# A change to a kernel

A Trainium2 kernel in raw Bass. Each change is traced through the code before it is run; then its result is given, and at the end why.

## The inputs

The reference program's inputs, by name, type and shape:

~~~text
L0_attn_hidden_states: float32 [2, 1024, 256]
L0_attn_Wqkv_w: float32 [4096, 256]
L0_attn_Wqkv_b: float32 [4096]
L0_attn_lambda_q1: float32 [128]
L0_attn_lambda_k1: float32 [128]
L0_attn_lambda_q2: float32 [128]
L0_attn_lambda_k2: float32 [128]
L0_attn_subln_w: float32 [256]
L0_attn_out_w: float32 [256, 2048]
L0_attn_out_b: float32 [256]
L0_ffn_W1: float32 [1024, 256]
L0_ffn_W2: float32 [256, 1024]
L0_ffn_W3: float32 [1024, 256]
L1_attn_Wq: float32 [256, 256]
L1_attn_bq: float32 [256]
L1_attn_Wk: float32 [256, 256]
L1_attn_bk: float32 [256]
L1_attn_Wv: float32 [256, 256]
L1_attn_bv: float32 [256]
L1_attn_Wo: float32 [256, 256]
L1_attn_bo: float32 [256]
L1_ffn_w12: float32 [8, 256, 256]
L1_ffn_w3: float32 [8, 256, 128]
L1_ffn_router_w: float32 [8, 256]
L1_ffn_expert_bias: float32 [8]
L1_ffn_sw1: float32 [1024, 256]
L1_ffn_sw2: float32 [1024, 256]
L1_ffn_sw3: float32 [256, 1024]
~~~

## The kernel

This version passes the check below. Parts that the changes do not touch are left out, as marked.

~~~python
from contextlib import ExitStack
import numpy as np
import concourse.bass as bass
from concourse import mybir
F32 = mybir.dt.float32
F32R = mybir.dt.float32r
BF16 = mybir.dt.bfloat16
ACT = mybir.ActivationFunctionType
ALU = mybir.AluOpType
AX = mybir.AxisListType
P = 128
B, T, HID = 2, 1024, 256
NT = T // P
KC = HID // P
HALF = 512
# ... lines 16 to 23 left out
UNITS0 = 12
SPLIT_STEPS = (8, 9, 10, 11)
# ... lines 26 to 34 stand in the diff
CH_F0, CH_SHARED, CH_ROUTED = 8, 8, 8
EXPERTS = 8
# ... lines 37 to 42 left out
def program(nc, d, ctx):
    def sem(name):
        return ctx.enter_context(nc.semaphore(name))
    def sb(name, shape, dt=F32, scope=ctx):
        return scope.enter_context(nc.sbuf_tensor(name, shape, dt))
    ps = [ctx.enter_context(nc.psum_tensor(f"ps{i}", [P, 2 * HALF], F32)) for i in range(4)]
    ring = [ps[0][:, 0:HALF], ps[0][:, HALF:], ps[1][:, 0:HALF], ps[1][:, HALF:]]
    xt_bank = [ps[2][:, 0:HALF], ps[2][:, HALF:], ps[3][:, 0:HALF], ps[3][:, HALF:]]
    X = sb("X", [P, NT, HID])
# ... lines 52 to 59 stand in the diff
    bb = sb("bb", [P, 4])
    rsel = sb("rsel", [P, 32])
    rbias = sb("rbias", [P, EXPERTS])
    first = sb("first", [P, EXPERTS])
# ... lines 64 to 73 left out
    with ExitStack() as s:
        mask_raw = sb("mask_raw", [P, P], F32, s)
# ... lines 76 to 85 left out
    with ExitStack() as s:
# ... lines 87 to 96 left out
        with ExitStack() as r:
            ramp = sb("ramp", [HEADS1, T], F32, r)
            ramp_hl = sb("ramp_hl", [HEADS1, 2, T], F32R, r)
            ones = sb("ones", [HEADS1, T], F32, r)
            zeros = sb("zeros", [2, T], F32, r)
        E1 = [sb(f"E1_{i}", [P, T], F32, s) for i in range(2)]
        E2 = [sb(f"E2_{i}", [P, T], F32, s) for i in range(2)]
        PT_h = [sb(f"PT_h{i}", [P, T], F32R, s) for i in range(2)]
        PT_l = [sb(f"PT_l{i}", [P, T], F32R, s) for i in range(2)]
# ... lines 106 to 113 left out
        On = [sb(f"On{i}", [P, 2, E0], F32, s) for i in range(2)]
        OT_h = [sb(f"OT_h{i}", [P, 4, P], F32R, s) for i in range(2)]
# ... lines 116 to 121 stand in the diff
    Wv_l = sb("Wv_l", [P, 2, KC, HID], F32R, s)
    Rw_raw = sb("Rw_raw", [P, KC, P], F32, s)
    Rw_h = sb("Rw_h", [P, KC, P], F32R, s)
    Rw_l = sb("Rw_l", [P, KC, P], F32R, s)
    Fw_raw = [sb(f"Fw_raw{i}", [P, FFN_COLS], F32, s) for i in range(2)]
    Wb_raw = sb("Wb_raw", [P, KC, 4 * P], F32, s)
# ... lines 128 to 137 stand in the diff
        LG = Hf[0]
        sc = sb("sc", [P, NT, EXPERTS], F32, s)
        sel = sb("sel", [P, NT, EXPERTS], F32, s)
        ta = sb("ta", [P, NT, EXPERTS], F32, s)
        tb = sb("tb", [P, NT, EXPERTS], F32, s)
        comb_oh = sb("comb_oh", [P, 2, NT, EXPERTS], F32, s)
        comb, oh = comb_oh[:, 0], comb_oh[:, 1]
        tm = sb("tm", [P, NT], F32, s)
# ... lines 146 to 160 stand in the diff
    w2_in = sem("w2_in")
    x_in = sem("x_in")
# ... lines 163 to 173 left out
    pre_dve = sem("pre_dve")
# ... lines 175 to 243 left out
    filled = sem("filled")
# ... lines 245 to 251 left out
    rows_ready = sem("rows_ready")
    rows_out = sem("rows_out")
# ... lines 254 to 260 stand in the diff
    nm_both = sem("nm_both")
    nm_hi = sem("nm_hi")
    nm_lo = sem("nm_lo")
    nt_ps = sem("nt_ps")
    n_done = sem("n_done")
    t_ready = sem("t_ready")
    t_used = sem("t_used")
    pv1_done = sem("pv1_done")
    ots_done = [sem("ots_done0"), sem("ots_done1")]
# ... lines 270 to 280 left out
    def tile(i, n=P):
# ... lines 282 to 288 stand in the diff
        return ps[2 if alone and t % 2 else 3][:, HALF:]
    def root_cols(a, half):
        return a.rearrange("p (h t) -> p h t", h=2)[:, :, tile(half, NT // 2)]
    def v_bank(t):
        return ps[3 - t % 2][:, HALF:HALF + E0]
# ... lines 294 to 300 left out
    def out0(s, late):
# ... lines 302 to 304 left out
        if not NT <= s < NT + NT // 2:
# ... lines 306 to 325 stand in the diff
                body(q, False)
        else:
            body(0, False)
        body(n - 1, True)
# ... lines 330 to 336 stand in the diff
        return kb, max(half, kb * P), half + HALF
    LN_B = 4 * NT
    UNITS_IT = UNITS0 + NT
# ... lines 340 to 345 stand in the diff
        def load_wa(g):
            sp.dma_start(Wa_raw[:], d["wa"][g]).then_inc(wa_in, 16)
        def load_ba(g):
            sp.dma_start(ba[:], d["ba"][g]).then_inc(ba_in, 16)
# ... lines 350 to 369 stand in the diff
            sp.dma_start(Fw_raw[j % 2][:, 0:2 * KC * P], d["fa"][c]).then_inc(fw_in[j % 2], 16)
# ... lines 371 to 373 left out
        sp.dma_start(w2a[:], d["w2"]).then_inc(w2_in, 16)
# ... lines 375 to 377 left out
        for t, src in ((ident, "ident"), (mask_raw, "mask"), (bb, "bb"), (rsel, "rsel"), (subln, "subln")):
            sp.dma_start(t[:], d[src]).then_inc(const_in, 16)
        for t, src in ((rows_bc, "rows"), (lam_in, "lam"), (rbias, "rbias"), (first, "first")):
            sp.dma_start(t[:], d[src].partition_broadcast(P)).then_inc(const_in, 16)
# ... lines 382 to 386 left out
        for r in range(2):
            sp.dma_start(d["krows"][:, r], ones[:]).then_inc(rows_out, 16)
        sp.dma_start(d["krows"][:, 2:4], ramp_hl[:].bitcast(F32)).then_inc(rows_out, 16)
        sp.dma_start(d["qrows"][0:2], zeros[:]).then_inc(rows_out, 16)
        sp.dma_start(d["qrows"][2:4], ones[0:2]).then_inc(rows_out, 16)
        sp.wait_ge(w2_out, 16)
        sp.wait_ge(rows_out, 80)
        with sp.Fori(0, B) as b:
# ... lines 395 to 407 left out
            sp.dma_start(Wv_raw[:], d["wvo"]).then_inc(wv_in, 16)
            sp.dma_start(Rw_raw[:], d["rw"]).then_inc(rw_in, 16)
            sp.dma_start(Wb_raw[:], d["wb"]).then_inc(wb_in, 16)
# ... lines 411 to 416 left out
            for c in range(2, CH_SHARED):
                if c == QUAD:
# ... lines 419 to 421 left out
                    for e in range(EXPERTS):
                        src = d["combs"].rearrange("(t e) p -> e t p", e=EXPERTS)[e]
                        sp.dma_start(comb_bc[:, e], src.partition_broadcast(P)).then_inc(comb_in, 16)
# ... lines 425 to 429 left out
            for q in range(STORES):
                sp.wait_ge(ln_done, LN_B * b + LN_B - NT + (q + 1) * (NT // STORES))
                t = slice(q * (NT // STORES), (q + 1) * (NT // STORES))
                sp.dma_start(d["out"][b].rearrange("(t p) n -> p t n", p=P)[:, t], X[:, t]).then_inc(out_done, 16)
        sp.wait_ge(out_done, 16 * STORES * B + 1)
    @block.tensor
    def _(pe):
# ... lines 437 to 485 left out
        def attn0_group(b, g, out, last):
# ... lines 487 to 495 left out
            def scores(n):
# ... lines 497 to 501 left out
                for m in range(2):
                    if n >= 1:
                        pe.wait_ge(exp_done[m], STEPS0 * it + n)
# ... lines 505 to 511 stand in the diff
                i = n % NT
                if n < NT:
                    pe.wait_ge(v_lo, NT * it + n + 1)
                pe.wait_ge(pt_lo, STEPS0 * it + n + 1)
                if n >= 1:
                    pe.wait_ge(o_done, STEPS0 * it + n)
                for kb in range(i + 1):
                    mm = pass3(pe, ps[3][:, 0:E0], PT_h[n % 2][:, tile(kb)], PT_l[n % 2][:, tile(kb)], V_h[:, kb, :], V_l[:, kb, :],
                               kb == 0, kb == i)
                mm.then_inc(pv_done, 1)
            def transpose_p(n):
# ... lines 523 to 527 left out
                for kb in range(n % NT + 1):
# ... lines 529 to 620 left out
                mm = pass3(pe, ring[n % 2], Wb_h[:, c, w], Wb_l[:, c, w], XT_h[:, c, x], XT_l[:, c, x], c == 0, c == KC - 1)
            mm.then_inc(u_mm, 1)
# ... lines 623 to 638 stand in the diff
            for i in range(4):
                mm = nc.tensor.transpose(ps[3][:, tile(i)], nmax1_cols[:, 4 * h + i, :].bitcast(F32), ident[:])
# ... lines 641 to 667 stand in the diff
                for half in range(2):
                    pe.wait_ge(ots_done[half], H + 2)
                for t in range(NT):
                    mm = nc.tensor.matmul(ps[3][:, HALF + tile(t, 32).start:HALF + tile(t, 32).stop], OTs[:, tile(t)], rsel[:],
                                          start=True, stop=True)
                mm.then_inc(o_ps, 1)
            for kind, n in slot1(h):
                if kind == "a":
                    score_piece(b, h + 1, n)
                elif kind == "t":
                    score_piece_t(n)
                elif kind == "n":
# ... lines 680 to 690 stand in the diff
                for c in range(KC):
                    for r in range(2):
                        mm = nc.tensor.transpose(xt_bank[j][:, c * 2 * P + r * P:c * 2 * P + (r + 1) * P],
                                                 O1[:, 2 * j + r, tile(c)], ident[:])
# ... lines 695 to 716 left out
        def router_weights(b):
            pe.wait_ge(rt_dve, R_B * b + R_B)
            nc.tensor.transpose(ps[0][:, 0:P], comb_oh[:].rearrange("p a t e -> p (a t e)"), ident[:]).then_inc(ct_ps, 1)
        for h in range(2):
            transpose_x(0, 0, h)
        pe.wait_ge(pre_dve, 8)
# ... lines 723 to 727 left out
        with pe.Fori(0, B) as b:
# ... lines 729 to 732 left out
            pe.wait_ge(pre_dve, 13)
# ... lines 734 to 741 left out
            for kind, n in FIRST1:
# ... lines 743 to 747 left out
                elif kind == "V":
                    values1(b, n)
                elif kind == "a":
                    if n == PIECES1 - 1:
                        pe.wait_ge(o_zero, b + 1)
                        pe.wait_ge(v1_done, NT * b + NT)
# ... lines 754 to 760 stand in the diff
            ffn(b, 1, CH_F0, CH_SHARED + CH_ROUTED)
            for h in range(2):
                transpose_x(b + 1, 0, h)
    @block.scalar
    def _(act):
        def x_parts(b, k, h):
            for j in (2 * h, 2 * h + 1):
                act.wait_ge(xt_ps, LN_B // 2 * b + 4 * k + j + 1)
                nc.scalar.copy(XT_h[:, :, tile(j, 2 * P)], xt_bank[j].rearrange("p (c n) -> p c n", c=KC)).then_inc(xt_hi, 1)
# ... lines 770 to 772 left out
        def split_wa(it, i):
            if i == 0:
                act.wait_ge(wa_in, 16 * it + 16)
                q = slice(2 * D0, UNITS0 // 2 * D0)
# ... lines 777 to 779 left out
            nc.scalar.copy(Wa_h[part], Wa_raw[part]).then_inc(wa_hi, 1)
# ... lines 781 to 784 left out
        def take0(it, u):
            if u < UNITS0:
                act.wait_ge(pj_mm, UNITS_IT * it + u + 1)
                dst = K_h[:, u // 2, tile(u % 2, HALF)] if u < 4 else \
                    Q_h[:, (u - 4) // 4, (u - 4) // 2 % 2, tile(u % 2, HALF)]
                nc.scalar.activation(dst, ring[u % 4], ACT.Identity, bias=ba[:, u // 2:u // 2 + 1]).then_inc(pj_hi, 1)
        def out_root(it, half):
            act.wait_ge(or_var, 2 * it + half + 1)
            nc.scalar.activation(root_cols(orms[:, 1], half), root_cols(orms[:, 0], half), ACT.Sqrt).then_inc(or_act, 1)
        def out_high(it, t, alone=False):
# ... lines 795 to 797 left out
            nc.scalar.copy(OT_h[t % 2][:], out_bank(t, alone).rearrange("p (c n) -> p c n", c=4)).then_inc(ot_hi, 1)
        def attn0_group(b, g, out, last):
# ... lines 800 to 804 left out
            def high(n):
# ... lines 806 to 809 left out
                nc.scalar.copy(PT_h[n % 2][:, 0:w], ps[2][:, 0:w]).then_inc(pt_hi, 1)
            def squares(n):
                act.wait_ge(o_done, STEPS0 * it + n + 1)
                act.wait_ge(sq_done, STEPS0 * it + n + 1)
                nc.scalar.activation(sq_junk[:].unsqueeze(1), O[:, n % NT, bass.ds(g % 2 * 2 + n // NT, 1), :], ACT.Square,
                                     accum_out=ssq[:, bass.ds(g % 2 * STEPS0 + n, 1)]).then_inc(sq_done, 1)
            for s in range(STEPS0):
# ... lines 817 to 821 left out
                for m, e in ((0, E1[s % 2]), (1, E2[s % 2])):
# ... lines 823 to 825 left out
                    nc.scalar.activation(e[:, 0:w], ps[m][:, 0:w], ACT.Exp, bias=nmax[:, s % 4, m:m + 1],
                                         accum_out=lsum[:, s % 4, m:m + 1]).then_inc(exp_done[m], 1)
                for t in v_tiles(s):
                    act.wait_ge(pj_dve, UNITS_IT * it + UNITS0 + t + 1)
                    nc.scalar.copy(V_h[:, t, :], O[:, t, bass.ds(g % 2 * 2 + 1, 1), :]).then_inc(v_hi, 1)
# ... lines 831 to 837 left out
            for kind, n in tail0(last):
# ... lines 839 to 848 left out
                elif kind == "v":
                    if n == STEPS0 - 2:
# ... lines 851 to 853 left out
                        nc.scalar.copy(Wo_h[:], Wo_raw[:]).then_inc(wo_hi, 1)
# ... lines 855 to 865 left out
        def ffn_split(b, c, j):
            cc = b * CHUNKS + c
            act.wait_ge(fw_in[j % 2], b * (CHUNKS * 16) + (c + (2 - j % 2)) * 16)
            nc.scalar.copy(Fw_h[j][:], Fw_raw[j % 2][:]).then_inc(fw_hi, 1)
        def ffn(b, c0, chunks, routed_from):
            def body(q, last, routed=False):
                for j in range(QUAD):
# ... lines 873 to 877 left out
                    for h in range(2):
                        act.wait_ge(gate_mm, 2 * cc + h + 1)
                        act.wait_ge(gu_used, 2 * cc + h + 1)
                        nc.scalar.activation(silu_g[h][:], ps[2 + h][:, 0:HALF], ACT.Silu).then_inc(silu_done, 1)
                        if routed:
                            act.wait_ge(hm_done, 2 * (b * EXPERTS + (c - (CH_F0 + CH_SHARED))) + h + 1)
                        else:
                            act.wait_ge(gu_used, 2 * cc + h + 3)
                        nc.scalar.copy(H_h[j % 2][:, tile(h, HALF)], Hf[j % 2][:, tile(h, HALF)]).then_inc(h_hi, 1)
            if routed_from is None:
                quads(act, chunks // QUAD, body)
            else:
                with act.Fori(0, (routed_from - c0) // QUAD) as q:
                    body(q, False)
                for q in range((routed_from - c0) // QUAD, chunks // QUAD):
                    body(q, q == chunks // QUAD - 1, True)
        def split_wb(it):
            act.wait_ge(wb_in, 16 * it + 16)
            nc.scalar.copy(Wb_h[:], Wb_raw[:]).then_inc(wb_hi, 1)
        def project1(b, n):
            r, h = unit1(n)
            act.wait_ge(u_mm, 8 * b + n + 1)
            nc.scalar.activation(QK_h[:, r, tile(h, HALF)], ring[n % 2], ACT.Identity, bias=bb[:, r:r + 1]).then_inc(u_hi, 1)
        def max_rows(b, h, half):
            rows = slice(h % 2 * SLOT1 + MAX_ROW, h % 2 * SLOT1 + MAX_ROW + 2)
            act.wait_ge(nt_ps, 2 * (HEADS1 * b + h) + half + 1)
            nc.scalar.copy(QS[rows, h // 2 % PAIRS1, tile(half, HALF)], ps[3][rows, 0:HALF]).then_inc(n_done, 1)
        def attn1_head(b, h):
            H = HEADS1 * b + h
# ... lines 907 to 916 stand in the diff
                elif kind == "c" and n == 0:
                    act.wait_ge(pv1_done, 3 * H + 1 + 3)
                    nc.scalar.copy(OTs[:, 0:HALF], ps[2][:, 0:HALF]).then_inc(ots_done[0], 1)
        def attn1_out(b):
            for j in range(NT // 2):
                act.wait_ge(o1t_ps, 4 * b + j + 1)
                nc.scalar.copy(O1T_h[:, :, tile(j, 2 * P)],
                               xt_bank[j].rearrange("p (c n) -> p c n", c=KC)).then_inc(o1t_hi, 1)
        def router(b):
            act.wait_ge(lg_t, b + 1)
            nc.scalar.activation(ta[:], ps[1][:].rearrange("p (t n) -> p t n", t=NT)[:, :, 0:EXPERTS], ACT.Exp,
                                 scale=-1.0).then_inc(sig_exp, 1)
# ... lines 929 to 937 left out
        act.wait_ge(pre_dve, 13)
        nc.scalar.activation(lam_exp[:], lam_sum[:], ACT.Exp).then_inc(pre_act, 1)
        with act.Fori(0, B) as b:
# ... lines 941 to 952 left out
            nc.scalar.copy(Wv_h[:], Wv_raw[:]).then_inc(wv_hi, 1)
# ... lines 954 to 957 left out
            for kind, n in FIRST1:
                if kind == "U":
# ... lines 960 to 966 stand in the diff
            attn1_out(b)
# ... lines 968 to 978 left out
    def _(dve):
# ... lines 980 to 985 left out
        def residual(b, k, t, y):
            nc.vector.tensor_tensor(X[:, t, :], y, X[:, t, :], ALU.add).then_inc(z_done, 1)
        def stats(b, k, t):
            dve.wait_ge(z_done, LN_B * b + NT * k + t + 1)
            nc.vector.bn_stats(st[:, t, :], X[:, t, :]).then_inc(ln_st, 1)
# ... lines 991 to 1018 left out
        def take0(it, u):
            h, l = (K_h, K_l) if u < 4 else (Q_h, Q_l)
            at = (slice(None), u // 2) if u < 4 else (slice(None), (u - 4) // 4, (u - 4) // 2 % 2)
# ... lines 1022 to 1026 left out
        def out_mean(it, g, half):
            dve.wait_ge(sq_done, STEPS0 * it + (STEPS0 if half else STEPS0 - NT // 2) + 1)
            nc.vector.tensor_scalar(root_cols(orms[:, 0], half), root_cols(ssq[:, bass.ds(g % 2 * STEPS0, STEPS0)], half),
                                    1.0 / E0, EPS, ALU.mult, ALU.add).then_inc(or_var, 1)
        def out_rstd(it, half):
            dve.wait_ge(or_act, 2 * it + half + 1)
            nc.vector.reciprocal(root_cols(orstd[:], half), root_cols(orms[:, 1], half)).then_inc(or_done, 1)
            dve.wait_ge(or_done, 2 * it + half + 1)
# ... lines 1035 to 1045 left out
        def attn0_group(b, g, out, last):
            it = b * GROUPS0 + g
            def project_out(s, late):
                for kind, t in out0(s, late) if out else ():
# ... lines 1050 to 1053 left out
                    else:
                        dve.wait_ge(y_mm, NT * (it - 1) + t + 1)
                        nc.vector.tensor_tensor(X[:, t, :], ring[t % 2 * 2 + 1][:, 0:HID], X[:, t, :],
                                                ALU.add).then_inc(y_added, 1)
# ... lines 1058 to 1069 left out
            def output(n):
                dve.wait_ge(pv_done, STEPS0 * it + n + 1)
                nc.vector.tensor_scalar(O[:, n % NT, bass.ds(g % 2 * 2 + n // NT, 1), :],
                                        ps[3][:, 0:E0].unsqueeze(1), rsum[:, n % 8, 0:1], None,
                                        ALU.mult).then_inc(o_done, 1)
            for s in range(STEPS0):
# ... lines 1076 to 1086 left out
                for m in range(2):
                    dve.wait_ge(s_ready[m], STEPS0 * it + s + 1)
                    nc.vector.tensor_reduce(nmax[:, s % 4, m:m + 1], ps[m][:, 0:(s % NT + 1) * P], AX.X, ALU.max,
                                            negate=True).then_inc(nmax_ready[m], 1)
                for t in v_tiles(s):
                    dve.wait_ge(pj_mm, UNITS_IT * it + UNITS0 + t + 1)
                    nc.vector.tensor_tensor(O[:, t, bass.ds(g % 2 * 2 + 1, 1), :], v_bank(t).unsqueeze(1),
                                            bva[:].unsqueeze(1), ALU.add).then_inc(pj_dve, 1)
# ... lines 1095 to 1123 left out
        def ffn(b, layer, c0, chunks, routed):
            if not routed:
# ... lines 1126 to 1128 left out
                nc.vector.memset(ps[1][:], 0.0).then_inc(y_zero, 1)
                if layer == 1:
                    dve.wait_ge(ct_ps, b + 1)
                    nc.vector.tensor_copy(combT[:], ps[0][0:NT * EXPERTS, 0:P]).then_inc(ct_copy, 1)
                    dve.wait_ge(ct_copy, b + 1)
                    nc.vector.memset(ps[0][:, 0:HALF], 0.0).then_inc(y_zero, 1)
            with dve.Fori(0, chunks // QUAD) as q:
                for j in range(QUAD):
                    c = q * QUAD + (c0 + j)
                    cc = b * CHUNKS + c
                    for h in range(2):
# ... lines 1140 to 1145 left out
                        if routed:
                            dve.wait_ge(gu_used, 2 * cc + h + 3)
                            dve.wait_ge(comb_in, EXPERTS * 16 * b + EXPERTS * 16)
                            nc.vector.tensor_tensor(Hf[j % 2][:, n], Hf[j % 2][:, n],
                                                    comb_bc[:, bass.ds(q * QUAD + j, 1), tile(h, 4)]
                                                    .rearrange("p e t n -> p (e t n)"), ALU.mult).then_inc(hm_done, 1)
        def ffn_out(b, k, c_end):
            def bank(t):
# ... lines 1154 to 1157 left out
            add_norm(b, k, bank, lambda t: ring[t // 2][:, tile(t % 2, HID)])
        def project1(b, n):
            r, h = unit1(n)
            dve.wait_ge(u_hi, 8 * b + n + 1)
            nc.vector.scalar_tensor_tensor(out=QK_l[:, r, tile(h, HALF)], in0=ring[n % 2], scalar=bb[:, r:r + 1],
                                           in1=QK_h[:, r, tile(h, HALF)].bitcast(F32), op0=ALU.add,
                                           op1=ALU.subtract).then_inc(u_lo, 1)
        def row_max(H, k):
# ... lines 1166 to 1173 stand in the diff
            tiles = tile(h, 4)
            dve.wait_ge(a_used, PIECES1 * H + k + 3)
            if h == 1:
                nc.vector.tensor_tensor(nmax1[:, tiles], nmax1_part[:, 0], nmax1_part[:, 1], ALU.min).then_inc(nm_both, 1)
                dve.wait_ge(nm_both, H + 1)
            full = nmax1[:, tiles].unsqueeze(2).to_broadcast([P, 4, 2])
            high, low = (nmax1_cols[:, tiles, MAX_ROW + i::SLOT1] for i in range(2))
            nc.vector.tensor_copy(high, full).then_inc(nm_hi, 1)
            dve.wait_ge(nm_hi, 2 * H + h + 1)
            nc.vector.tensor_tensor(low, full, high.bitcast(F32), ALU.subtract).then_inc(nm_lo, 1)
        def attn1_head(b, h):
            H = HEADS1 * b + h
            def output(h):
                H = HEADS1 * b + h
                summed = ps[3][:, HALF:HALF + NT * 32].rearrange("p (t e) -> p t e", t=NT)
                dve.wait_ge(o_ps, H + 1)
                nc.vector.reciprocal(rsum1[:], summed[:, :, D1]).then_inc(rs1_done, 1)
                dve.wait_ge(rs1_done, H + 1)
                nc.vector.tensor_tensor(O1[:, :, tile(h, D1)], summed[:, :, 0:D1],
                                        rsum1[:].unsqueeze(2).to_broadcast([P, NT, D1]), ALU.mult).then_inc(o1_done, 1)
            for kind, n in slot1(h):
# ... lines 1195 to 1206 stand in the diff
                n = tile(j, 2 * P)
                nc.vector.tensor_tensor(O1T_l[:, :, n], xt_bank[j].rearrange("p (c n) -> p c n", c=KC),
# ... lines 1209 to 1212 left out
        def router(b):
            for h in range(2):
                dve.wait_ge(lg_mm, 2 * b + h + 1)
                nc.vector.tensor_copy(LG[:, tile(h, HALF)], ps[0][:, tile(h, HALF)]).then_inc(lg_copy, 1)
            dve.wait_ge(sig_exp, b + 1)
            done = [0]
            def then(ins):
                done[0] += 1
                ins.then_inc(rt_dve, 1)
                dve.wait_ge(rt_dve, R_B * b + done[0])
# ... lines 1223 to 1245 left out
            assert done[0] == R_B
        dve.wait_ge(w2_in, 32)
        src, dst = w2a, w2b
        for n, h in enumerate((1, 2, 4)):
            v, o = (a[:].rearrange("p (g r h) n -> p g r (h n)", r=2, h=h) for a in (src, dst))
            nc.vector.tensor_tensor(o[:, :, 0], v[:, :, 0], v[:, :, 1], ALU.add).then_inc(pre_dve, 1)
            nc.vector.tensor_tensor(o[:, :, 1], v[:, :, 0], v[:, :, 1], ALU.subtract).then_inc(pre_dve, 1)
            dve.wait_ge(pre_dve, 2 + 2 * n)
            src, dst = dst, src
# ... lines 1255 to 1257 left out
        nc.vector.tensor_copy(hada[:], hada_raw[:]).then_inc(pre_dve, 1)
        nc.vector.tensor_copy(w2_h[:], src[:]).then_inc(pre_hi, 1)
        dve.wait_ge(pre_hi, 1)
# ... lines 1261 to 1268 stand in the diff
                                           accum_out=lam_sum[:, k:k + 1]).then_inc(pre_dve, 1)
        nc.vector.tensor_scalar(subln[:], subln[:], 1.0 - LAMBDA_INIT, None, ALU.mult)
        dve.wait_ge(pre_act, 1)
        nc.vector.scalar_tensor_tensor(out=neglam[:], in0=lam_exp[:, 1:2], scalar=-LAMBDA_INIT, in1=lam_exp[:, 0:1],
                                       op0=ALU.add, op1=ALU.subtract).then_inc(pre_dve, 1)
        dve.wait_ge(pre_dve, 14)
# ... lines 1275 to 1280 left out
        with dve.Fori(0, B) as b:
# ... lines 1282 to 1288 left out
            attn0_group(b, GROUPS0 - 1, True, True)
            attn0_out(b)
# ... lines 1291 to 1297 stand in the diff
                        x_parts(b, 2, 1)
                    project1(b, n)
                elif kind == "V":
                    dve.wait_ge(v1_mm, NT * b + n + 1)
                    nc.vector.tensor_tensor(Vs[:, n, :, 0:D1], ring[2 + n % 2][:, 0:HID].rearrange("p (h e) -> p h e", h=HEADS1),
                                            rows_bc[:, 2, :].rearrange("p (h e) -> p h e", h=HEADS1),
                                            ALU.add).then_inc(v1_done, 1)
                    if n == 0:
# ... lines 1306 to 1312 stand in the diff
            router(b)
# ... lines 1314 to 1319 left out
    def _(pool):
        def low(dst, full, high):
            return nc.gpsimd.tensor_tensor(dst, full, high.bitcast(F32), ALU.subtract)
        def split_wa(it, i):
            pool.wait_ge(wa_hi, 4 * it + i + 1)
            part = (slice(None), i // 2, tile(i % 2, PROJ0 // 2))
            low(Wa_l[part], Wa_raw[part], Wa_h[part]).then_inc(wa_lo, 1)
        def attn0_group(b, g, last):
            it = b * GROUPS0 + g
            for n in range(STEPS0):
# ... lines 1330 to 1336 left out
                nc.gpsimd.tensor_tensor(e1, e1, e2, ALU.add).then_inc(p_ready, 1)
# ... lines 1338 to 1372 left out
        def add_bias(src, row):
            nc.gpsimd.tensor_tensor(X[:], src[:], rows_bc[:, row, :].unsqueeze(1).to_broadcast([P, NT, HID]),
                                    ALU.add).then_inc(xb_done, 1)
        def ffn(b, c0, chunks):
            def body(q, last):
                for j in range(QUAD):
                    c = q * QUAD + (c0 + j)
                    if not (last and j == QUAD - 1):
                        ffn_split(b, c + 1, (j + 1) % QUAD)
                    for h in range(2):
                        n = tile(h, HALF)
                        pool.wait_ge(h_hi, 2 * (b * CHUNKS + c) + h + 1)
# ... lines 1385 to 1391 stand in the diff
            low(Wb_l[:], Wb_raw[:], Wb_h[:]).then_inc(wb_lo, 1)
# ... lines 1393 to 1396 left out
        for free in (a_used, t_used):
            pool.sem_inc(free, 2)
        pool.sem_inc(pv1_done, 3)
        for free in (*ots_done, o1_done):
# ... lines 1401 to 1406 left out
        with pool.Fori(0, B) as b:
# ... lines 1408 to 1412 left out
                attn0_group(b, g, False)
# ... lines 1414 to 1419 stand in the diff
            pool.wait_ge(xt_ps, LN_B // 2 * b + 12)
            add_bias(X, 1)
# ... lines 1422 to 1426 left out
def kernel(**inputs):
# ... lines 1428 to 1431 left out
    def rows(w):
        return w.T.reshape(-1, P, w.shape[0]).transpose(1, 0, 2)
# ... lines 1434 to 1481 left out
    d["krows"] = nc.dram_tensor("krows", (HEADS1, 4, T), F32, kind="Internal").ap()
    d["qrows"] = nc.dram_tensor("qrows", (4, T), F32, kind="Internal").ap()
    d["combs"] = nc.dram_tensor("combs", (NT * EXPERTS, P), F32, kind="Internal").ap()
# ... lines 1485 to 1487 left out
~~~

## The check

Each version is built for the chip and then run in the instruction-level simulator with its race detector on. The run must end, and the outputs must be finite and agree with the reference within bounds. A version can fail by a data race, a semaphore race, a deadlock, NaN or inf, wrong values, a read of memory that it has not written, or a refusal by the build. The simulator fills memory that was never written with NaN and refuses most reads of bytes that still belong to an earlier tile. The race detector takes semaphore waits and drains, with what follows from them, as order. Queue order serves between TensorE's matmuls and transposes, except in the row-tile case below; on another engine it does not order a compute instruction's write after an earlier compute instruction's read, whatever the distance. It also counts as data races, when nothing orders them, two engines on one PSUM bank and 32-partition quadrant, reads included; two matmuls from different row tiles of one tiling mode into one bank and quadrant; and two Pool instructions in which different Q7 cores both read or both write the same 16 partitions, the cores being counted from each operand's start partition. A wait on an engine's compute instruction covers its earlier compute instructions. Most reads of SBUF or PSUM bytes last written under another tensor's name are refused, padding included.

## Change 1, to the kernel above

~~~diff
--- before.py
+++ after.py
@@ -26,9 +26,10 @@
 STEPS0 = 2 * NT
 HEADS1, D1 = 16, 16
 SLOT1 = 64
-ROWS1 = 52
+LOW_K1 = 48
 PAIRS1 = 4
-STACK_LOADS = 8
+BUFS1 = 4
+STACK_LOADS = 4
 PIECES1 = 12
 MAX_ROW = 32
 SCALE1 = float(D1 ** -0.5)
@@ -52,8 +53,8 @@
     XT_h = sb("XT_h", [P, KC, T], F32R)
     XT_l = sb("XT_l", [P, KC, T], F32R)
     ident = sb("ident", [P, P])
-    ident_bf = sb("ident_bf", [P, P], BF16)
-    mask_bf = sb("mask_bf", [P, P], BF16)
+    ident_r = sb("ident_r", [P, P], F32R)
+    mask_r = sb("mask_r", [P, P], F32R)
     rows_bc = sb("rows_bc", [P, 3, HID])
     subln = sb("subln", [P, KC])
     eps_col = sb("eps_col", [P, 1])
@@ -116,6 +117,7 @@
         OT_l = [sb(f"OT_l{i}", [P, 4, P], F32R, s) for i in range(2)]
     s = ctx
     Vs = sb("Vs", [P, NT, HEADS1, 32], F32, s)
+    causal = sb("causal", [P, HALF], BF16, s)
     nmax1_cols = sb("nmax1_cols", [P, NT, P], F32R, s)
     Wv_raw = sb("Wv_raw", [P, 2, KC, HID], F32, s)
     Wv_h = sb("Wv_h", [P, 2, KC, HID], F32R, s)
@@ -128,10 +130,10 @@
     Wb_h = sb("Wb_h", [P, KC, 4 * P], F32R, s)
     Wb_l = sb("Wb_l", [P, KC, 4 * P], F32R, s)
     with ExitStack() as s:
+        comb_bc = sb("comb_bc", [P, EXPERTS, NT, P], F32, s)
         Fw_h = [sb(f"Fw_h{i}", [P, FFN_COLS], F32R, s) for i in range(QUAD)]
         Fw_l = [sb(f"Fw_l{i}", [P, FFN_COLS], F32R, s) for i in range(QUAD)]
         silu_g = [sb(f"silu_g{i}", [P, HALF], F32, s) for i in range(2)]
-        comb_bc = sb("comb_bc", [P, EXPERTS, NT, P], F32, s)
         Hf = [sb(f"Hf{i}", [P, T], F32, s) for i in range(2)]
         H_h = [sb(f"H_h{i}", [P, T], F32R, s) for i in range(2)]
         H_l = [sb(f"H_l{i}", [P, T], F32R, s) for i in range(2)]
@@ -146,15 +148,16 @@
         combT = sb("combT", [NT * EXPERTS, P], F32, s)
         Xn = sb("Xn", [P, NT, HID], F32, s)
     with ExitStack() as s:
+        QS = sb("QS", [P, BUFS1, T], F32R, s)
+        KS = sb("KS", [P, PAIRS1, T], F32R, s)
         QK_h = sb("QK_h", [P, 4, T], F32R, s)
         QK_l = sb("QK_l", [P, 4, T], F32R, s)
-        QS = sb("QS", [P, PAIRS1, T], F32R, s)
-        KS = sb("KS", [P, PAIRS1, T], F32R, s)
         PT = sb("PT", [P, PIECES1, HALF], F32, s)
         nmax1 = sb("nmax1", [P, NT], F32, s)
         nmax1_part = sb("nmax1_part", [P, 2, NT // 2], F32, s)
         rsum1 = sb("rsum1", [P, NT], F32, s)
-        OTs = sb("OTs", [P, T], F32, s)
+        OTs = Wv_raw[:].rearrange("p a c n -> p (a c n)")
+        masked = Wb_raw
         O1 = sb("O1", [P, NT, HID], F32, s)
         O1T_h, O1T_l = QS[:, 0:KC], QS[:, KC:2 * KC]
     const_in = sem("const_in")
@@ -254,7 +257,8 @@
     u_mm = sem("u_mm")
     u_hi = sem("u_hi")
     u_lo = sem("u_lo")
-    stack_in = [sem(f"stack_in{i}") for i in range(2 * PAIRS1)]
+    ks_in = [sem(f"ks_in{i}") for i in range(PAIRS1)]
+    qs_in = [sem(f"qs_in{i}") for i in range(BUFS1)]
     o_zero = sem("o_zero")
     a_ready = sem("a_ready")
     a_used = sem("a_used")
@@ -282,7 +286,7 @@
         return slice(i * n, (i + 1) * n)
     def key_span(i):
         w = (i + 1) * P
-        return [(a, min(max(w, a + 2 * P), a + HALF)) for a in range(0, w, HALF)]
+        return [(a, min(w, a + HALF)) for a in range(0, w, HALF)]
     def v_tiles(s):
         return (2 * s, 2 * s + 1) if s < 2 else (s + 2,) if s + 2 < NT else ()
     def out_bank(t, alone):
@@ -306,20 +310,20 @@
             return []
         return [("t", i) for i in (t + late,) if i < NT] + [("y", t - 1 + late)]
     def slot1(h):
-        order = """t0 t1 a0 a1 o0 t2 a2 a3 n1 t3 a4 a5 t4 t5 v0 t6 a6 a7 t7 n0 t8 a8 a9 t9 v1 t10 a10 t11 a11
-                   v2 c0 c1""".split()
+        order = """t0 a0 t1 a1 n1 w2 a2 t2 a3 t3 a4 a5 c1 t4 a6 t5 v0 a7 o0 t6 n0 a8 t7 c0 t8 a9 t9 v1 a10 t10 a11
+                   t11""".split()
         tokens = [(x.rstrip("0123456789"), int(x.lstrip("abcdefghijklmnopqrstuvwxyz"))) for x in order]
         if h == 0:
-            tokens.remove(("o", 0))
+            tokens = [t for t in tokens if t[0] not in ("w", "o") and t != ("c", 1)]
         if h == HEADS1 - 1:
-            tokens = [t for t in tokens if t[0] != "a" and t != ("n", 0)] + [("end", 0)]
+            tokens = [t for t in tokens if t[0] != "a" and t != ("n", 0)]
+        if h == HEADS1:
+            tokens = [("w", 2), ("c", 1), ("o", 0)]
         return tokens
     FIRST1 = [(x.rstrip("0123456789"), int(x.lstrip("abcdefghijklmnopqrstuvwxyzVU"))) for x in
               """U0 U1 V0 V1 U2 U3 V2 V3 U4 U5 V4 V5 U6 U7 V6 V7 a0 a1 a2 a3 a4 a5 a6 a7 a8 a9 n0 a10 a11""".split()]
     def unit1(n):
         return 2 * (n // 4) + n % 2, n // 2 % 2
-    def slot_rows(h, n=ROWS1):
-        return slice(h % 2 * SLOT1, h % 2 * SLOT1 + n)
     def quads(eng, n, body):
         if n > 2:
             with eng.Fori(0, n - 1) as q:
@@ -330,7 +334,7 @@
     def a_piece(k):
         i, a = (k, 0) if k < 4 else (4 + (k - 4) // 2, (k - 4) % 2 * HALF)
         z = min((i + 1) * P, a + HALF)
-        return i, a, z, max(z, a + 2 * P)
+        return i, a, z, z
     def t_piece(k):
         kb = k % 4 + (4 if k >= 8 else 0)
         half = 0 if k < 4 else HALF
@@ -340,6 +344,7 @@
     R_B = 20
     STORES = 4
     CONSTS = 9
+    FILLS = 8
     block = ctx.enter_context(nc.Block())
     @block.sync
     def _(sp):
@@ -350,20 +355,28 @@
             sp.dma_start(bva[:], d["bva"][g].partition_broadcast(P)).then_inc(ba_in, 16)
         def load_stack(b, p):
             half, slot = p // PAIRS1, p % PAIRS1
+            q, k = 2 * half, 2 * half + 1
+            if p == 0:
+                sp.wait_ge(filled, FILLS * b + FILLS)
+                sp.nop(nofuse=True)
             if slot == 0:
                 sp.wait_ge(u_lo, 8 * b + 4 * half + 4)
+            if p >= PAIRS1:
+                sp.wait_ge(t_ready, PIECES1 * (HEADS1 * b + 2 * (p - PAIRS1) + 2))
+            ks = KS[:, slot].bitcast(F32)
             for h in (2 * p, 2 * p + 1):
                 at, heads = h % 2 * SLOT1, slice(h % 8 * D1, h % 8 * D1 + D1)
-                if half:
-                    sp.wait_ge(t_ready, PIECES1 * (HEADS1 * b + h - 2 * PAIRS1 + 1))
-                done = stack_in[h % (2 * PAIRS1)]
-                q, k = 2 * half, 2 * half + 1
-                for dst, row, src in ((QS, at, QK_h[heads, q]), (KS, at, QK_h[heads, k]), (QS, at + D1, QK_l[heads, q]),
-                                      (KS, at + D1, QK_h[heads, k]), (QS, at + ROWS1 - D1, QK_h[heads, q]),
-                                      (KS, at + ROWS1 - D1, QK_l[heads, k])):
-                    sp.dma_start(dst[row:row + D1, slot].bitcast(F32), src.bitcast(F32)).then_inc(done, 16)
-                for dst, src in ((QS, d["qrows"]), (KS, d["krows"][h])):
-                    sp.dma_start(dst[at + MAX_ROW:at + MAX_ROW + 4, slot].bitcast(F32), src).then_inc(done, 16)
+                for row, src in ((at, QK_h), (at + D1, QK_h), (at + LOW_K1, QK_l)):
+                    sp.dma_start(ks[row:row + D1], src[heads, k].bitcast(F32)).then_inc(ks_in[slot], 16)
+                sp.dma_start(ks[at + MAX_ROW:at + MAX_ROW + 4], d["krows"][h]).then_inc(ks_in[slot], 16)
+            for h in (2 * p, 2 * p + 1):
+                at, heads = h % 2 * SLOT1, slice(h % 8 * D1, h % 8 * D1 + D1)
+                if h >= BUFS1:
+                    sp.wait_ge(t_ready, PIECES1 * (HEADS1 * b + h - BUFS1 + 1))
+                qs, done = QS[:, h % BUFS1].bitcast(F32), qs_in[h % BUFS1]
+                for row, src in ((at, QK_h), (at + D1, QK_l), (at + LOW_K1, QK_h)):
+                    sp.dma_start(qs[row:row + D1], src[heads, q].bitcast(F32)).then_inc(done, 16)
+                sp.dma_start(qs[at + MAX_ROW:at + MAX_ROW + 4], d["qrows"]).then_inc(done, 16)
         def load_chunk(b, c, j, down):
             cc = b * CHUNKS + c
             sp.wait_ge(fw_lo, cc + 1)
@@ -505,7 +518,7 @@
                     for a, z in key_span(i):
                         mm = pass3(pe, ps[m][:, a:z], Q_h[:, h, m, tile(i)], Q_l[:, h, m, tile(i)],
                                    K_h[:, m, a:z], K_l[:, m, a:z], True, True)
-                    mm = nc.tensor.matmul(ps[m][:, tile(i)], ident_bf[:], mask_bf[:],
+                    mm = nc.tensor.matmul(ps[m][:, tile(i)], ident_r[:], mask_r[:],
                                           start=False, stop=True, skip_group_check=True)
                     mm.then_inc(s_ready[m], 1)
             def weigh_values(n):
@@ -623,16 +636,15 @@
         def score_piece(b, h, k):
             H = HEADS1 * b + h
             if k == 0:
-                pe.wait_ge(stack_in[h % (2 * PAIRS1)], 16 * STACK_LOADS * (2 * b + h // (2 * PAIRS1) + 1))
+                pe.wait_ge(ks_in[h // 2 % PAIRS1], 32 * STACK_LOADS * (2 * b + h // (2 * PAIRS1) + 1))
+                pe.wait_ge(qs_in[h % BUFS1], 16 * STACK_LOADS * (HEADS1 // BUFS1 * b + h // BUFS1 + 1))
             if h == 0 and k < 2:
                 pe.wait_ge(u_lo, 8 * b + 7 + k)
             pe.wait_ge(a_used, PIECES1 * H + k + 1)
             i, a, z, scored = a_piece(k)
-            bank, slot, at = ps[0][:, tile(k % 2, HALF)], h // 2 % PAIRS1, slot_rows(h)
-            mm = nc.tensor.matmul(bank[:, 0:scored - a], QS[at, slot, tile(i)], KS[at, slot, a:scored], start=True, stop=True)
-            if z == (i + 1) * P:
-                mm = nc.tensor.matmul(bank[:, z - P - a:z - a], ident_bf[:], mask_bf[:], start=False, stop=True,
-                                      skip_group_check=True)
+            bank = ps[0][:, tile(k % 2, HALF)]
+            mm = nc.tensor.matmul(bank[:, 0:z - a], QS[:, h % BUFS1, tile(i)], KS[:, h // 2 % PAIRS1, a:z], start=True,
+                                  stop=True)
             mm.then_inc(a_ready, 1)
         def max_rows(H, h):
             pe.wait_ge(nm_lo, 2 * H + h + 1)
@@ -641,27 +653,28 @@
             mm.then_inc(nt_ps, 1)
         def attn1_head(b, h):
             H = HEADS1 * b + h
-            def score_piece_t(k):
-                if k in (0, 4):
-                    pe.wait_ge(n_done, 2 * H + (2 if k else 1))
-                pe.wait_ge(t_used, PIECES1 * H + k + 1)
-                kb, a, z = t_piece(k)
-                bank, base = ps[1][:, tile(k % 2, HALF)], z - HALF
-                n, slot, at = min(a, z - 2 * P), h // 2 % PAIRS1, slot_rows(h)
-                mm = nc.tensor.matmul(bank[:, n - base:], KS[at, slot, tile(kb)], QS[at, slot, n:z], start=True, stop=True)
+            def score_piece_t(n):
+                if n in (0, 4):
+                    pe.wait_ge(n_done, 2 * H + (2 if n else 1))
+                pe.wait_ge(t_used, PIECES1 * H + n + 1)
+                kb, a, z = t_piece(n)
+                bank, base = ps[1][:, tile(n % 2, HALF)], z - HALF
+                mm = nc.tensor.matmul(bank[:, a - base:], KS[:, h // 2 % PAIRS1, tile(kb)], QS[:, h % BUFS1, a:z],
+                                      start=True, stop=True)
                 if a == kb * P:
-                    mm = nc.tensor.matmul(bank[:, a - base:a - base + P], mask_bf[:], ident_bf[:], start=False, stop=True,
+                    mm = nc.tensor.matmul(bank[:, a - base:a - base + P], mask_r[:], ident_r[:], start=False, stop=True,
                                           skip_group_check=True)
                 mm.then_inc(t_ready, 1)
-            def weigh_values(rd):
-                pe.wait_ge(t_used, PIECES1 * H + 4 * rd + 4 + 2)
-                if rd < 2:
-                    pe.wait_ge(ots_done[rd], H + 1)
+            def weigh_values(h, wave):
+                H = HEADS1 * b + h
+                pe.wait_ge(t_used, PIECES1 * H + 4 * wave + 4 + 2)
+                if wave < 2:
+                    pe.wait_ge(ots_done[wave], H + 1)
                 for c in range(4):
-                    kb, a, z = t_piece(4 * rd + c)
+                    kb, a, z = t_piece(4 * wave + c)
                     mm = nc.tensor.matmul(ps[2][32 * c:32 * c + 32, a:z], Vs[:, kb, h, :],
-                                          PT[:, 4 * rd + c, a - (z - HALF):], start=rd < 2, stop=True,
-                                          skip_group_check=rd == 2, tile_position=(0, 32 * c))
+                                          PT[:, 4 * wave + c, a - (z - HALF):], start=wave < 2, stop=True,
+                                          skip_group_check=wave == 2, tile_position=(0, 32 * c))
                 mm.then_inc(pv1_done, 1)
             def output(H):
                 pe.wait_ge(o1_done, H + 1)
@@ -680,11 +693,11 @@
                     pe.wait_ge(n_done, 2 * H + 2 - n)
                     max_rows(H + 1 - n, n)
                 elif kind == "v":
-                    weigh_values(n)
+                    weigh_values(h, n)
+                elif kind == "w":
+                    weigh_values(h - 1, n)
                 elif kind == "o":
                     output(H - 1)
-                elif kind == "end":
-                    output(H)
         def attn1_out(b):
             pe.wait_ge(o1_done, HEADS1 * b + HEADS1 + 1)
             for j in range(NT // 2):
@@ -754,7 +767,7 @@
                     score_piece(b, 0, n)
                 elif kind == "n":
                     max_rows(b * HEADS1, n)
-            for h in range(HEADS1):
+            for h in range(HEADS1 + 1):
                 attn1_head(b, h)
             attn1_out(b)
             router(b)
@@ -907,10 +920,11 @@
             for kind, n in slot1(h):
                 if kind == "t":
                     kb, a, z = t_piece(n)
+                    at = a - (z - HALF)
                     if n % 4 == 0:
                         act.wait_ge(pv1_done, 3 * H + n // 4 + 1)
                     act.wait_ge(t_ready, PIECES1 * H + n + 1)
-                    nc.scalar.activation(PT[:, n, a - (z - HALF):], ps[1][:, n % 2 * HALF + a - (z - HALF):(n % 2 + 1) * HALF],
+                    nc.scalar.activation(PT[:, n, at:], ps[1][:, n % 2 * HALF + at:(n % 2 + 1) * HALF],
                                          ACT.Exp, scale=SCALE1).then_inc(t_used, 1)
                 elif kind == "n":
                     max_rows(b, h + 1 - n, n)
@@ -960,7 +974,7 @@
                     project1(b, n)
                 elif kind == "n":
                     max_rows(b, 0, n)
-            for h in range(HEADS1):
+            for h in range(HEADS1 + 1):
                 attn1_head(b, h)
             act.wait_ge(rw_in, 16 * b + 16)
             nc.scalar.copy(Rw_h[:], Rw_raw[:]).then_inc(rw_hi, 1)
@@ -1166,8 +1180,14 @@
             i, a, z, _ = a_piece(k)
             dst = nmax1[:, i:i + 1] if i < 4 else nmax1_part[:, k % 2, i - 4:i - 3]
             dve.wait_ge(a_ready, PIECES1 * H + k + 1)
-            nc.vector.tensor_reduce(dst, ps[0][:, k % 2 * HALF:k % 2 * HALF + z - a], AX.X, ALU.max,
-                                    negate=True).then_inc(a_used, 1)
+            if z == (i + 1) * P:
+                dve.nop(nofuse=True)
+                nc.vector.tensor_tensor_reduce(out=masked[:, k % 2, 0:z - a], in0=ps[0][:, k % 2 * HALF:k % 2 * HALF + z - a],
+                                               in1=causal[:, HALF - (z - a):], scale=-1.0, scalar=3e38, op0=ALU.add,
+                                               op1=ALU.min, accum_out=dst).then_inc(a_used, 1)
+            else:
+                nc.vector.tensor_reduce(dst, ps[0][:, k % 2 * HALF:(k % 2 + 1) * HALF], AX.X, ALU.max,
+                                        negate=True).then_inc(a_used, 1)
             if k not in (3, PIECES1 - 1):
                 return
             h = 0 if k == 3 else 1
@@ -1195,12 +1215,10 @@
                 if kind == "a":
                     row_max(H + 1, n)
                 elif kind == "c" and n == 1:
-                    dve.wait_ge(pv1_done, 3 * H + 3 + 3)
+                    dve.wait_ge(pv1_done, 3 * H + 3)
                     nc.vector.tensor_copy(OTs[:, HALF:], ps[2][:, HALF:]).then_inc(ots_done[1], 1)
                 elif kind == "o":
                     output(h - 1)
-                elif kind == "end":
-                    output(h)
         def attn1_out(b):
             for j in range(NT // 2):
                 dve.wait_ge(o1t_hi, 4 * b + j + 1)
@@ -1261,8 +1279,8 @@
         nc.vector.tensor_tensor(w2_l[:], src[:], w2_h[:].bitcast(F32), ALU.subtract).then_inc(pre_dve, 1)
         dve.wait_ge(const_in, CONSTS * 16)
         nc.vector.memset(eps_col[:], EPS).then_inc(pre_dve, 1)
-        nc.vector.tensor_copy(ident_bf[:], ident[:]).then_inc(pre_dve, 1)
-        nc.vector.tensor_copy(mask_bf[:], mask_raw[:]).then_inc(pre_dve, 1)
+        nc.vector.tensor_copy(ident_r[:], ident[:]).then_inc(pre_dve, 1)
+        nc.vector.tensor_copy(mask_r[:], mask_raw[:]).then_inc(pre_dve, 1)
         for k in range(2):
             nc.vector.tensor_tensor_reduce(out=lam_prod[:, k, :], in0=lam_in[:, 2 * k, :], in1=lam_in[:, 2 * k + 1, :],
                                            scale=1.0, scalar=0.0, op0=ALU.mult, op1=ALU.add,
@@ -1291,7 +1309,7 @@
             x_parts(b, 1, 1)
             ffn(b, 0, 0, CH_F0, False)
             ffn_out(b, 1, CH_F0)
-            dve.wait_ge(filled, 2 * b + 2)
+            dve.wait_ge(filled, FILLS * b + FILLS)
             for kind, n in FIRST1:
                 if kind == "U":
                     if n == 2:
@@ -1306,7 +1324,7 @@
                         nc.vector.memset(ps[2][:, 0:HALF], 0.0).then_inc(o_zero, 1)
                 elif kind == "a":
                     row_max(b * HEADS1, n)
-            for h in range(HEADS1):
+            for h in range(HEADS1 + 1):
                 attn1_head(b, h)
             attn1_out(b)
             x_parts(b, 3, 1)
@@ -1385,7 +1403,8 @@
                         low(H_l[j % 2][:, n], Hf[j % 2][:, n], H_h[j % 2][:, n]).then_inc(h_lo, 1)
                     if c0 == 0 and c < len(fills):
                         nc.gpsimd.memset(*fills[c]).then_inc(filled, 1)
-            fills = [(nmax1_cols[:].bitcast(F32), 0.0), (Vs[:], 1.0)]
+            fills = [(nmax1_cols[:].bitcast(F32), 0.0), (Vs[:], 1.0)] + \
+                [(a[:, tile(i, 2)].bitcast(F32), 0.0) for a in (QS, KS) for i in range(2)]
             quads(pool, chunks // QUAD, body)
         def split_wb(it):
             pool.wait_ge(wb_hi, it + 1)
@@ -1414,6 +1433,8 @@
             attn0_group(b, GROUPS0 - 1, True)
             attn0_out(b)
             ffn(b, 0, CH_F0)
+            nc.gpsimd.memset(causal[:, 0:HALF - P], 0.0).then_inc(filled, 1)
+            nc.gpsimd.tensor_copy(causal[:, HALF - P:], mask_r[:].bitcast(F32)).then_inc(filled, 1)
             pool.wait_ge(wv_hi, b + 1)
             low(Wv_l[:], Wv_raw[:], Wv_h[:]).then_inc(wv_lo, 1)
             split_wb(b)
~~~

### Trace

1. Hunks, in order.
- Constants: `ROWS1` becomes `LOW_K1 = 48`; `BUFS1 = 4`; `STACK_LOADS` 8 to 4.
- `ident_bf`/`mask_bf` become F32R `ident_r`/`mask_r`; `causal` (BF16) is added.
- `comb_bc` opens the FFN scope; `QS` and `KS` open the attention-1 scope; `QS` has `BUFS1` slots; `OTs` is `Wv_raw`, `masked` is `Wb_raw`.
- `stack_in` becomes `ks_in[4]` and `qs_in[4]`; `key_span` and `a_piece` lose their 256-column minimum.
- `slot1` is reordered, with a slot 16; `slot_rows` goes; `FILLS = 8`.
- `load_stack` is rewritten; `score_piece` and `score_piece_t` use all 128 rows; wave 2 moves to the next slot.
- ACT: an `at` local and a 17th slot. DVE: masked reduction, `c1` wait, converts, `filled` wait. Pool: four more fills and two `causal` writes.

2. Stack layout. K rows for one head: 0-15 `QK_h`, 16-31 `QK_h`, 32-35 `krows`, 48-63 `QK_l`. Q rows: `QK_h`, `QK_l`, `qrows`, `QK_h` at 48. The products are KhQh, KhQl and KlQh. Rows 36-47, and the other head's half of each Q buffer, rest on the fills. Fills are `tile(0,2)` and `tile(1,2)` of both tensors, so all four slots of each are zeroed. The other half of K is finite, since both heads load before PE passes `ks_in`.

3. Counts. One K pair gives 2 * 4 * 16 = 128, matching `32 * STACK_LOADS`; for h = 9, b = 0 the wait is 256, the second load of slot 0. One Q head gives 64; h = 5 waits `qs_in[1]` for 64 * 2 = 128. Fills: six in the list plus two for `causal`, which is 8 per batch and equals `FILLS`. These close.

4. Masking. For k = 3, i = 3, a = 0, z = 512: `causal[:, 0:]` has the mask in its last 128 columns, the diagonal block. For k = 4, z = 512 differs from 640, so the plain reduce runs. For k = 11, i = 7, a = 512, z = 1024, again width 512. With `scale=-1.0` and `ALU.min` the result is the negated maximum. Is rewriting `masked` slot 1 at k = 5, 7, 9, 11 ordered? PE waits `a_used` for 12H + k + 1 with two pre-increments, so `a_ready` for k implies piece k-2 is done. Closed. in0 is PSUM and in1 SBUF, which VectorE may read together.

5. Wave 2. For head H, `w2` runs in slot H+1 before `t8`, whose ACT wait `3 * (H+1) + 3` is met by exactly those waves plus the initial 3. DVE `c1` waits `3 * (H+1) + 3`, the same count. PE wave 1 of the new head waits `ots_done[1]` at H+2, which that copy supplies; `c1` stands before `v1`. `output(H - 1)` waits both copies of that head. Slot 16 holds `w2 c1 o0`, so head 15 finishes. No cycle appears.

6. Who writes the maximum rows of `QS`? PE now reads `QS[:, h % BUFS1, ...]`, and SP loads `QS[:, h % BUFS1]`. The ACT helper `max_rows` is in no hunk and still reads `nc.scalar.copy(QS[rows, h // 2 % PAIRS1, tile(half, HALF)], ps[3][rows, 0:HALF])`, with `rows` from `h % 2 * SLOT1 + MAX_ROW`. By hand:
- h = 0: buffer 0, rows 32-33, correct.
- h = 1: buffer 0, rows 96-97; PE reads buffer 1.
- h = 2: buffer 1, rows 32-33; PE reads buffer 2.
- h = 3: buffer 1, rows 96-97; PE reads buffer 3.
- h = 4: buffer 2, rows 32-33; PE reads buffer 0.
So head 1 never gets its maximum, and nonzero rows enter halves that must be zero. Head 4 reads buffer 0 rows 96-97, holding head 1's negated maximum, against the ones of `krows`.

7. Does the stray write also meet a DMA? Head 5 loads buffer 1 at `at` = 64: `qs[at + MAX_ROW:at + MAX_ROW + 4]` is rows 96-99. Its wait is `t_ready >= 12 * (5 - 4 + 1)` = 24, met when head 1's t pieces are done. ACT writes head 3's half 0 into buffer 1, rows 96-97, at token `n0` of slot 2, after head 2's t6. That is later than the SP wait. The ACT write waits only `nt_ps`; behind it are PE's `nm_lo` and `n_done` waits. The only wait on head 5's load is `qs_in[1] >= 128`, at PE's first score piece of head 5, in slot 4. Nothing makes ACT wait for that DMA, and SP does not wait for ACT's write. The Trainium skill's DMA page says that only the full completion increment shows the data has landed. These are two unordered writes to the same bytes.

8. Is there an earlier conflict? Head 1's half 0 goes into buffer 0, columns 0-511, in slot 0 after t6; PE's t4 onward reads columns 512 up, and ACT has waited `t_ready` for t0-t3. Head 4's load touches buffer 0 rows 0-35 and 48-63, not 96. Head 2's stray rows 32-33 of buffer 1 miss head 5's rows 64 up. Each of these is ordered or disjoint. Head 5's load against head 3's write is the first race; head 6's load (buffer 2, rows 32-35, wait 36) against head 4's write in slot 3 repeats it.

9. Aliases. `masked` is first written after `a_ready`, behind the U projections that need `Wb_l`; PE's wait on `wb_lo` is in left-out lines. `OTs` likewise follows the V projections, whose `wv_lo` wait is also left out. `comb_bc` occupies 8 * 8 * 128 * 4 = 32768 bytes, as do `QS` plus `KS`; the fills in layer 0 touch no live routed data. `causal` is rebuilt every batch before `FILLS` is reached. No fault is shown here.

10. Weighing. The unedited `max_rows` index is certain to damage the scores, but wrong values are compared only at the end. NaN would need an exponential overflow, which the unshifted scores do not establish. The same line creates a write-write race in SBUF between head 5's query DMA and ACT's head 3 maximum, on every schedule and already in batch 0. The detector meets that first, so a data race is forecast, with wrong values as the next candidate.

Verdict before the run: it fails with a data race (chance of passing: 3 in 100).

### Result

The version produced NaN or inf.

~~~text
NonfiniteError: rsum1 has 13248 nonfinite elements, 80.859375%
~~~

## Trying a fix

Step 6 found this. Step 6's line is the cause: `max_rows` sends head 1's negated maximum to buffer 0, so its scores reach `Exp` unshifted. The 13248 elements are `rsum1` broadcast over `D1` = 16: 828 of 1024 values, against 16384 read. The index must follow `h % BUFS1`.

~~~diff
--- before.py
+++ after.py
@@ -915,5 +915,5 @@
             rows = slice(h % 2 * SLOT1 + MAX_ROW, h % 2 * SLOT1 + MAX_ROW + 2)
             act.wait_ge(nt_ps, 2 * (HEADS1 * b + h) + half + 1)
-            nc.scalar.copy(QS[rows, h // 2 % PAIRS1, tile(half, HALF)], ps[3][rows, 0:HALF]).then_inc(n_done, 1)
+            nc.scalar.copy(QS[rows, h % BUFS1, tile(half, HALF)], ps[3][rows, 0:HALF]).then_inc(n_done, 1)
         def attn1_head(b, h):
             H = HEADS1 * b + h
~~~

Each maximum now lands in the buffer and rows that PE reads for that head, and the other half stays zero because buffer and head share parity. The write follows the query load through `qs_in`, `a_ready`, `nm_lo` and `nt_ps`; the reload of head h + 4 follows it through `n_done` and `t_ready`. No count or space changes. The remaining risk is a fault behind left-out waits on the aliased `Wv_raw` and `Wb_raw`, which weighs little. Chance of passing: 88 in 100.

The patched version passed the check.

The run confirms that the one index clears the nonfinite `rsum1` and that no further fault shows in the check; the patched version was not run on a chip. It does not show whether an inf or a zero sum came first, nor which head the message caught. The remark on the waits for `Wv_raw` and `Wb_raw` rests on left-out lines. The patch cures the fault, adds no wait and gives up no overlap or part of the change.

## Why change 1 failed

The rule that decides the case: a head's shift must land in the buffer that PE reads for that head. The rule comes from the code itself, where `QS[:, h % BUFS1, ...]` is read. The old and the new index agree only for heads 0, 7, 8 and 15, so twelve heads lack their own maximum.

The `ACT.Exp, scale=SCALE1` call has no bias that could make up for it. With `SCALE1` = 0.25, fp32 overflow needs a score above about 355. A sum that underflowed to zero would give inf in `rsum1`, which `reciprocal` writes.

Before the change, reader and writer shared `h // 2 % PAIRS1`, which protected this line. A chip would be harmed: the same arithmetic lacks the shift. Chip behaviour was not run.

The trace in hindsight. Step 6 found the line, but step 10 chose the wrong outcome. It said that NaN needs an overflow "which the unshifted scores do not establish" and that wrong values are compared only at the end. The path from the `Exp` call through `OTs[:, tile(t)], rsel[:]` to `reciprocal` was not traced. The printed code makes nonfinite values in `rsum1` a strong candidate, though not their exact number.

Step 7's unordered pair, head 5's query DMA against head 3's stray write to buffer 1, stands on the printed waits, but the message does not report it. Step 10's claim that the detector meets it first had no support. The patched version lacks that pair: head 3 writes buffer 3, and the next load there, for head 7, waits in batch 0 for `t_ready` of 48, after head 3's transposed pieces.

To carry over. When a change re-indexes a buffer ring, list every writer and reader, unedited helpers included, and compare their slots for several heads. If the misplaced value is a softmax shift, follow exp, the sum and the reciprocal for inf and NaN before ranking a race first.
